# A change to a kernel

A Trainium2 kernel in raw Bass. Each change is traced through the code before it is run; then its result is given, and at the end why.

## The inputs

The reference program's inputs, by name, type and shape:

~~~text
x: float32 [32, 64, 256]
ctx_512: float32 [32, 1601, 64]
L0_xattn_Wq: float32 [256, 256]
L0_xattn_Wkv_expand: float32 [512, 64]
L0_xattn_Wout: float32 [256, 256]
L0_attn_Wq: float32 [256, 2048]
L0_attn_Wk: float32 [256, 512]
L0_attn_Wv: float32 [256, 512]
L0_attn_Wo: float32 [2048, 256]
L0_ffn_norm_w: float32 [256]
L0_ffn_w_gv: float32 [2048, 256]
L0_ffn_w_out: float32 [256, 1024]
~~~

## The kernel

This version passes the check below. Parts that the changes do not touch are left out, as marked.

~~~python
from contextlib import ExitStack
import numpy as np
import concourse.bass as bass
from concourse import mybir
F32 = mybir.dt.float32
F32R = mybir.dt.float32r
BF16 = mybir.dt.bfloat16
ALU = mybir.AluOpType
ACT = mybir.ActivationFunctionType
AX = mybir.AxisListType
ADD_ALL = bass.bass_isa.ReduceOp.add
P = 128
BATCH, SQ, D = 32, 64, 256
L = 64
ROWS = BATCH * SQ
TILES = ROWS // P
CT = 4
CHUNKS = TILES // CT
CR = CT * P
CB = CR // SQ
KD = D // P
XH, XD = 16, 16
OCT = 8
XV = XD + 1
AH, AG, AD = 16, 4, 128
PAIRS = AH // 2
GH = AH // AG
FH = 4 * D
FK = FH // P
HALF = FH // 2
EPS = 1e-5
QB = 127.0
# ... lines 33 to 40 stand in the diff
def build(nc, x, ctxT, x_wqT, x_wkT, x_wvT, x_woutT, a_wq, a_wk, a_wv, a_wo, f_norm, f_wgvT, f_woutT,
          c_ident, c_causal, c_cosq, c_cosk, out):
    es = ExitStack()
    with es:
        def sb(name, shape, dt=F32):
            return es.enter_context(nc.sbuf_tensor(name, shape, dt))
        def sem(name):
            return es.enter_context(nc.semaphore(name))
        xres = sb("xres", [P, TILES, D])
        ident = sb("ident", [P, P])
        ident_bf = sb("ident_bf", [P, P], BF16)
        causal = sb("causal", [P, SQ])
        cosq = sb("cosq", [P, SQ])
# ... lines 54 to 59 left out
        carrier = sb("carrier", [P, 4 + CHUNKS])
# ... lines 61 to 64 left out
        hT_hi = sb("hT_hi", [P, KD, CR], F32R)
        hT_lo = sb("hT_lo", [P, KD, CR], F32R)
        stage = sb("stage", [P, 2, PIECE])
        wq_hi = sb("wq_hi", [P, KD, AH * AD], F32R)
        wq_lo = sb("wq_lo", [P, KD, AH * AD], F32R)
        wkv_hi = sb("wkv_hi", [P, 2, KD, AG * AD], F32R)
        wkv_lo = sb("wkv_lo", [P, 2, KD, AG * AD], F32R)
        wo_hi = sb("wo_hi", [P, AH, D], F32R)
        wo_lo = sb("wo_lo", [P, AH, D], F32R)
# ... lines 74 to 78 left out
        small = sb("small", [P, 8, 16])
# ... lines 80 to 84 left out
        with ExitStack() as p1:
            def sb1(name, shape, dt=F32):
                return p1.enter_context(nc.sbuf_tensor(name, shape, dt))
# ... lines 88 to 99 left out
        with ExitStack() as p2:
            def sb2(name, shape, dt=F32):
                return p2.enter_context(nc.sbuf_tensor(name, shape, dt))
            kT = sb2("kT", [P, AG, CR])
            vpad = sb2("vpad", [P, 2, CT, AG * AD])
            oT_hi = sb2("oT_hi", [P, 2, GH, CR], F32R)
            oT_lo = sb2("oT_lo", [P, 2, GH, CR], F32R)
# ... lines 107 to 109 left out
        with ExitStack() as p3:
            def sb3(name, shape, dt=F32):
                return p3.enter_context(nc.sbuf_tensor(name, shape, dt))
# ... lines 113 to 116 left out
        psum = es.enter_context(nc.psum_tensor("psum", [P, 8, 512], F32))
# ... lines 118 to 124 left out
        s_norm = sem("norm_weights_loaded")
# ... lines 126 to 138 left out
        s_rstd = sem("rstd_ready")
# ... lines 140 to 164 left out
        p2_hn = sem("p2_rows_normalised")
        p2_hT = sem("p2_rows_transposed")
        p2_hi = sem("p2_hT_hi_ready")
        p2_lo = sem("p2_hT_lo_ready")
        p2_k = sem("p2_k_projected")
        p2_v = sem("p2_v_projected")
        p2_ke = sem("p2_k_in_sbuf")
        p2_ve = sem("p2_v_in_sbuf")
        p2_q = sem("p2_q_projected")
        p2_qe = sem("p2_q_in_sbuf")
        p2_sT = sem("p2_scoresT_ready")
        p2_se = sem("p2_scoresT_in_sbuf")
        p2_s = sem("p2_scores_ready")
        p2_mx = sem("p2_max_ready")
        p2_sh = sem("p2_scores_shifted")
        p2_e = sem("p2_exp_ready")
        p2_rs = sem("p2_sum_steps")
        p2_p = sem("p2_probs_ready")
        p2_pT = sem("p2_probs_transposed")
        p2_pe = sem("p2_probsT_in_sbuf")
        p2_o = sem("p2_pv_ready")
        p2_oh = sem("p2_oT_hi_ready")
        p2_ol = sem("p2_oT_lo_ready")
        p2_w = sem("p2_wo_head_done")
        p2_y = sem("p2_yT_ready")
        p2_ye = sem("p2_yT_in_sbuf")
        p2_yt = sem("p2_y_ready")
        p2_x = sem("p2_residual_updated")
# ... lines 193 to 196 left out
        p3_t = sem("p3_rows_rounded")
# ... lines 198 to 210 left out
        qT1 = qT_sb[:, :].rearrange("p (m r) -> p m r", m=KD)
        qT2 = qT_sb[:, :].rearrange("p (e b q) -> p e b q", e=2, b=CB)
        xwq_raw = pT_sb[:, 0, 0:KD * D].rearrange("p (k n) -> p k n", k=KD)
        sT_sb = sc_sb[:, 0, 0:CR]
        s2_sb = sc_sb[:, 0, CR:2 * CR]
        yT_sb = sc_sb[:, 1, :].rearrange("p (c r) -> p c r", c=KD)
        pT2 = pT_sb[:, :, :].rearrange("p g (t n) -> p g t n", t=CT)
        u_sb = hn
        ur_sb = stage[:, 0, :].rearrange("p (i d) -> p i d", i=2)
        ln_sb = stage[:, 1, :].rearrange("p (i d) -> p i d", i=2)
        def bank(i, n=1):
            return psum[:, i:i + n, :].rearrange("p b n -> p (b n)")
        def f32(ap):
# ... lines 224 to 229 stand in the diff
        def has(c, o):
            return not isinstance(c, int) or 0 <= c * CT + o < TILES
        def k_on_p(w):
            return w.rearrange("(k p) n -> p k n", p=P)
        gv_flat = f_wgvT.rearrange("(p k) n -> p (k n)", p=P)
# ... lines 235 to 238 left out
        att_pieces = [cols(wq_d, (wq_hi, wq_lo), k, n) for k in range(KD) for n in range(0, AH * AD, PIECE)]
        att_pieces += [cols(d, (wkv_hi[:, i], wkv_lo[:, i]), k, 0)
                       for i, d in enumerate((wk_d, wv_d)) for k in range(KD)]
# ... lines 242 to 248 left out
        def transpose(dst, src, idn):
            return nc.tensor.matmul(dst, src, idn, start=True, stop=True, is_transpose=True)
        block = es.enter_context(nc.Block())
        @block.sync
        def _(sp):
# ... lines 254 to 263 left out
            for c in range(CHUNKS):
# ... lines 265 to 267 left out
                for h in range(OCT):
                    rows = slice(h * XD, (h + 1) * XD)
# ... lines 270 to 277 left out
            sp.wait_ge(p1_x, TILES)
            sp.dma_start(norm_w[:, :], f_norm.to_broadcast([P, D])).then_inc(s_norm, 16)
            with sp.Fori(0, CHUNKS) as it:
                sp.wait_ge(p3_y, it * CT + CT)
                sp.dma_start(out_d[:, bass.ds(it * CT, CT), :],
                             xres[:, bass.ds(it * CT, CT), :]).then_inc(s_out, 16)
# ... lines 284 to 338 left out
        def _(act):
# ... lines 340 to 350 left out
            def k_front(c):
                act.wait_ge(p1_k, c + 1)
                nc.scalar.copy(kraw[:, :, :], bank(0, 2)).then_inc(p1_ke, 1)
            def h_front(c):
                act.wait_ge(p1_hT, c + 1)
                nc.scalar.copy(hT_hi[:, :, :], bank(2, 2)).then_inc(p1_hi, 1)
            def q_front(c):
                act.wait_ge(p1_q, c + 1)
                nc.scalar.mul(qT_sb[:, :], bank(2, 2), XD ** -0.5).then_inc(p1_qe, 1)
            def phase_1(it, more):
# ... lines 361 to 363 left out
                act.wait_ge(p1_kbd, (it + 1) * KD * OCT * 16)
# ... lines 365 to 372 left out
                def evacuate_probs(j):
                    act.wait_ge(p1_pT, it * CT + j + 1)
                    nc.scalar.copy(pT_sb[:, j % 2, :], bank(4, 2)).then_inc(p1_pe, 1)
                def evacuate_oT(j):
                    act.wait_ge(p1_oT, it * CT + j + 1)
                    nc.scalar.copy(xoT[:, :, :], psum[:, 7, D:2 * D]).then_inc(p1_oe, 1)
# ... lines 379 to 402 left out
            k_front(0)
            h_front(0)
            q_front(0)
            with act.Fori(0, CHUNKS - 1) as it:
                phase_1(it, True)
            phase_1(CHUNKS - 1, False)
            def h_front(c):
                act.wait_ge(p2_hT, c + 1)
                nc.scalar.copy(hT_hi[:, :, :], bank(0, 2)).then_inc(p2_hi, 1)
            def v_front(c, j):
# ... lines 413 to 471 stand in the diff
                def round_rows(o):
                    t = c * CT + o
                    act.wait_ge(p3_f, FACTORS * t + 2)
                    if has(c, o - 2):
                        act.wait_ge(p3_qT, t - 1)
                    nc.scalar.activation(ur_sb[:, o % 2, :], u_sb[:, o % U, :], ACT.Identity,
                                         bias=round_bias[:, 0:1],
                                         scale=rowf[:, (o - AHEAD) % U, INV:INV + 1]).then_inc(p3_t, 1)
# ... lines 480 to 486 left out
                def gate(o, h):
# ... lines 488 to 493 left out
                    nc.scalar.activation(silu[:, h, :], bank(2 * h), ACT.Silu,
                                         scale=rowf[:, (o - AHEAD) % U, WORTH:WORTH + 1]).then_inc(p3_sg, 1)
                def round_hidden(o):
                    t = c * CT + o
                    act.wait_ge(p3_f, FACTORS * (t + AHEAD) + 2)
# ... lines 499 to 528 left out
        def _(dve):
# ... lines 530 to 547 left out
            def chunk_stats(use, first, n):
                for j in range(CT):
                    nc.vector.bn_stats(bn[:, j, :], xres[:, first + j, :]).then_inc(s_stat, 1)
                dve.wait_ge(s_stat, n * 2 * CT + CT)
                nc.vector.memset(carrier[:, 0:1], 0.0)
                for j in range(CT):
                    nc.vector.bn_aggr(mv_c[:, j, :], bn[:, j, :]).then_inc(s_stat, 1)
                dve.wait_ge(s_stat, (n + 1) * 2 * CT)
                last = nc.vector.tensor_scalar(veps[:, use, bass.ds(first, CT)], mv_c[:, :, 1],
                                               1.0, EPS, ALU.mult, ALU.add)
                if use == 2:
                    nc.vector.tensor_scalar(veps[:, 3, bass.ds(first, CT)], mv_c[:, :, 1],
                                            1.0 + EPS, EPS * EPS, ALU.mult, ALU.add)
                nc.vector.tensor_scalar(mv[:, bass.ds(first, CT), :], mv_c[:, :, :],
                                        1.0, None, ALU.mult).then_inc(s_mv, 1)
            def normalise(use, it, done):
                for j in range(CT):
                    nc.vector.tensor_scalar(hn[:, j, :], xres[:, it * CT + j, :],
                                            mv[:, it * CT + j, 0:1], rstd[:, use, bass.ds(it * CT + j, 1)],
                                            ALU.subtract, ALU.mult).then_inc(done, 1)
            def per_head(ap, n):
                return ap.unsqueeze(2).to_broadcast([P, ap.shape[1], n])
            def low_half(hi_ready, lo_ready, banks, c):
                dve.wait_ge(hi_ready, c + 1)
                nc.vector.tensor_tensor(hT_lo[:, :, :].rearrange("p k r -> p (k r)"), bank(banks, 2),
                                        f32(hT_hi[:, :, :]).rearrange("p k r -> p (k r)"),
                                        ALU.subtract).then_inc(lo_ready, 1)
            def v_front(c):
                dve.wait_ge(p1_v, c + 1)
                for e in range(2):
                    rows = slice(e * SQ, (e + 1) * SQ)
                    last = nc.vector.tensor_copy(
                        vbd[rows, :, :, e, 0:XD],
                        psum[rows, 0:2, :].rearrange("p c (b g v) -> p (c b) g v", b=CB // 2, g=OCT))
                last.then_inc(p1_ve, 1)
            def phase_1(it, more):
                def softmax_shift(j):
                    n, i = it * CT + j, j % 2
                    s = sc_sb[:, i, :].rearrange("p (h k) -> p h k", h=XH)
                    ps = bank(2 * i, 2).rearrange("p (h k) -> p h k", h=XH)
# ... lines 588 to 595 left out
                def normalise_o(j):
# ... lines 597 to 601 left out
                    nc.vector.tensor_tensor(on_sb[:, i, :].rearrange("p (h v) -> p h v", h=XH),
                                            o[:, :, 0:XD], per_head(small[:, 2 + i, :], XD),
                                            ALU.mult).then_inc(p1_on, 1)
                def update_residual(j):
                    n = it * CT + j
                    dve.wait_ge(p1_y, n + 1)
                    nc.vector.tensor_tensor(xres[:, n, :], xres[:, n, :], psum[:, 7, 0:D],
                                            ALU.add).then_inc(p1_x, 1)
# ... lines 610 to 618 left out
                if more:
                    dve.wait_ge(s_rstd, 2 * it + 2)
# ... lines 621 to 635 left out
            dve.wait_ge(s_rstd, 1)
# ... lines 637 to 646 left out
            nc.vector.memset(vpad[0:SQ, 1, :, :], 0.0).then_inc(s_set_dve, 1)
            dve.wait_ge(s_tot, 1)
            nc.vector.tensor_reduce(wmean[:, :], wtot[:, :, :], AX.X, ALU.add).then_inc(s_set_dve, 1)
            dve.wait_ge(s_set_dve, 5)
            for i, n in enumerate((2 * FH * D, FH * D)):
                last = nc.vector.tensor_scalar(wscale[:, i:i + 1], wmean[:, i:i + 1], 1.0 / n, 1e-5,
                                               ALU.mult, ALU.max)
            last.then_inc(s_set_dve, 1)
            dve.wait_ge(s_set_dve, 6)
            nc.vector.reciprocal(winv[:, :], wscale[:, :]).then_inc(s_scale, 1)
            def per_batch(cos):
                return cos[:, :].unsqueeze(1).to_broadcast([P, CB, SQ])
# ... lines 659 to 666 stand in the diff
                    dve.wait_ge(s_rstd, c + o // CT + 2 * CHUNKS + 1)
                    if has(c, o - U):
                        dve.wait_ge(p3_t, t - U + 1)
                    nc.vector.tensor_scalar(u_sb[:, o % U, :], xres[:, t, :], mv[:, t, 0:1],
                                            rstd[:, 3, bass.ds(t, 1)], ALU.subtract,
                                            ALU.mult).then_inc(p3_n, 1)
                def rows_max(o):
                    t = c * CT + o
                    dve.wait_ge(p3_u, t + 1)
                    nc.vector.tensor_reduce(rowf[:, (o - AHEAD) % U, STEP:STEP + 1], u_sb[:, o % U, :],
                                            AX.X, ALU.max, apply_absolute_value=True).then_inc(p3_um, 1)
                def hidden(o, h):
# ... lines 679 to 682 left out
                    hs = slice(h * HALF, (h + 1) * HALF)
                    nc.vector.scalar_tensor_tensor(hid[:, o % 2, hs], bank(2 * h + 1),
                                                   rowf[:, (o - AHEAD) % U, WORTH:WORTH + 1],
                                                   silu[:, h, :], ALU.mult, ALU.mult).then_inc(p3_h, 1)
                def hidden_max(o, h):
                    t = c * CT + o
                    dve.wait_ge(p3_h, 2 * t + h + 1)
                    nc.vector.tensor_reduce(rowf[:, o % U, H0_MAX + h:H0_MAX + h + 1],
                                            hid[:, o % 2, h * HALF:(h + 1) * HALF],
                                            AX.X, ALU.max, apply_absolute_value=True).then_inc(p3_hm, 1)
                def finish(o):
# ... lines 694 to 696 left out
                    nc.vector.scalar_tensor_tensor(xres[:, t, :], psum[:, 7, 0:D],
                                                   rowf[:, o % U, WORTH + 1:WORTH + 2],
                                                   xres[:, t, :], ALU.mult, ALU.add).then_inc(p3_y, 1)
                for j in part:
                    n, f = c * CT + j, rowf[:, j % U, :]
                    rows, hid_rows = has(c, j + AHEAD), has(c, j)
# ... lines 703 to 719 left out
                    if not (rows or hid_rows):
                        continue
                    a, b = (0 if rows else 1), (2 if hid_rows else 1)
                    if rows:
                        dve.wait_ge(p3_um, n + AHEAD + 1)
                    if hid_rows:
                        dve.wait_ge(p3_mm, n + 1)
                    nc.vector.tensor_scalar(f[:, STEP + a:STEP + b], f[:, STEP + a:STEP + b], 1e-5, 1.0 / QB,
                                            ALU.max, ALU.mult).then_inc(p3_f, 1)
                    dve.wait_ge(p3_f, FACTORS * (n + AHEAD) + 1)
# ... lines 730 to 812 stand in the diff
            phase_3(CHUNKS - 1, steps(CHUNKS - 1))
        @block.tensor
        def _(pe):
            def three_passes(dst, w_hi, w_lo, m_hi, m_lo, k, nk=KD):
                nc.tensor.matmul(dst, w_hi, m_hi, start=k == 0, stop=False)
                nc.tensor.matmul(dst, w_lo, m_hi, start=False, stop=False)
                return nc.tensor.matmul(dst, w_hi, m_lo, start=False, stop=k == nk - 1)
            def transpose_rows(c, banks, normalised, done):
                for j in range(CT):
                    pe.wait_ge(normalised, c * CT + j + 1)
                    for k in range(KD):
                        last = transpose(psum[:, banks + k, j * P:(j + 1) * P], hn[:, j, k * P:(k + 1) * P],
                                         ident[:, :])
                last.then_inc(done, 1)
# ... lines 827 to 830 left out
            def k_front(c):
                pe.wait_ge(s_ctx, c * 16 + 16)
                for m in range(KD):
                    last = nc.tensor.matmul(bank(m), xwk[:, m * P:(m + 1) * P], ctx_c[:, :],
                                            start=True, stop=True)
                last.then_inc(p1_k, 1)
            def v_front(c):
                pe.wait_ge(p1_ke, c + 1)
                w_par = xwv[:, :].rearrange("p (g e v) -> p e g v", e=2, v=XD)
                for b in range(CB):
                    for e in range(2):
                        last = nc.tensor.matmul(
                            psum[e * SQ:(e + 1) * SQ, b // 4, (b % 4) * P:(b % 4 + 1) * P],
                            ctx_c[:, b * SQ:(b + 1) * SQ], w_par[:, e, :, :], start=True, stop=True,
                            skip_group_check=True)
                last.then_inc(p1_v, 1)
            def q_front(c):
                pe.wait_ge(p1_lo, c + 1)
                for m in range(KD):
                    ms = slice(m * P, (m + 1) * P)
# ... lines 851 to 854 left out
            def phase_1(it, more):
                def scores(j):
                    if j == 0:
                        pe.wait_ge(p1_qe, it + 1)
                        pe.wait_ge(p1_kbd, (it + 1) * KD * OCT * 16)
# ... lines 860 to 862 left out
                    for m in range(KD):
                        for e in range(2):
                            b = 2 * j + e
                            last = nc.tensor.matmul(
                                psum[e * SQ:(e + 1) * SQ, 2 * (j % 2) + m, :], qT1[:, m, b * SQ:(b + 1) * SQ],
                                kbd[:, m, b, :, :].rearrange("p h k -> p (h k)"), start=True, stop=True,
                                skip_group_check=True)
                    last.then_inc(p1_s, 1)
                def transpose_probs(j):
                    pe.wait_ge(p1_p, it * CT + j + 1)
                    if j >= 1:
                        pe.wait_ge(p1_pe, it * CT + j)
                    for g in range(OCT):
                        last = transpose(psum[:, 4 + g // 4, (g % 4) * P:(g % 4 + 1) * P],
                                         sc_sb[:, j % 2, g * P:(g + 1) * P], ident[:, :])
                    last.then_inc(p1_pT, 1)
                def attend(j):
                    pe.wait_ge(p1_pe, it * CT + j + 1)
                    for g in range(OCT):
                        for e in range(2):
                            b = 2 * j + e
                            last = nc.tensor.matmul(
                                psum[e * SQ:(e + 1) * SQ, 6, g * 2 * XV:(g + 1) * 2 * XV],
                                pT_sb[:, j % 2, g * P + e * SQ:g * P + (e + 1) * SQ],
                                vbd[:, b, g, :, :].rearrange("p e v -> p (e v)"), start=True, stop=True,
                                skip_group_check=True)
                    last.then_inc(p1_o, 1)
# ... lines 890 to 927 left out
                attend(3)
                project(2)
                if more:
# ... lines 931 to 933 left out
            k_front(0)
            transpose_rows(0, 2, p1_hn, p1_hT)
            v_front(0)
            q_front(0)
            with pe.Fori(0, CHUNKS - 1) as it:
# ... lines 939 to 1098 stand in the diff
                    t = c * CT + o
                    pe.wait_ge(p3_t, t + 1)
                    if has(c, o - 1):
                        pe.wait_ge(p3_qe, t)
                    for k in range(KD):
                        last = transpose(psum[:, 6, k * P:(k + 1) * P],
                                         ur_sb[:, o % 2, k * P:(k + 1) * P], ident[:, :])
                    last.then_inc(p3_qT, 1)
                def gate_value(o, h):
                    t = c * CT + o
                    if h == 0:
# ... lines 1110 to 1117 stand in the diff
                            last = nc.tensor.matmul(bank(b), uT_sb[:, o % 2, k * P:(k + 1) * P],
                                                    wgv[:, k, c0:c0 + HALF],
                                                    start=k == 0, stop=k == KD - 1)
                    last.then_inc(p3_gv, 1)
                def transpose_hidden(o):
                    t = c * CT + o
# ... lines 1124 to 1129 stand in the diff
                    last.then_inc(p3_hT, 1)
                def down(o):
                    t = c * CT + o
                    pe.wait_ge(p3_he, t + 1)
                    if has(c, o - 1):
                        pe.wait_ge(p3_y, t)
                    for k in range(FK):
                        last = nc.tensor.matmul(psum[:, 7, 0:D], hidT[:, o % 2, k * P:(k + 1) * P],
# ... lines 1138 to 1190 left out
~~~

## The check

Each version is built for the chip and then run in the instruction-level simulator with its race detector on. The run must end, and the outputs must be finite and agree with the reference within bounds. A version can fail by a data race, a semaphore race, a deadlock, NaN or inf, wrong values, a read of memory that it has not written, or a refusal by the build. The simulator fills memory that was never written with NaN and refuses most reads of bytes that still belong to an earlier tile.

## Change 1, to the kernel above

~~~diff
--- before.py
+++ after.py
@@ -33,8 +33,6 @@
 H0_MAX, H1_MAX, STEP, INV, WORTH = 0, 1, 2, 4, 6
 ROUND = 1.5 * 2.0 ** 23
 PIECE = 512
-K_BANK = (0, 1, 3, 0)
-V_BANK = (1, 3, 0, 1)
 U = 4
 AHEAD = 3
 FACTORS = 3
@@ -224,6 +222,16 @@
             return ap.bitcast(F32)
         x_d = x.rearrange("(t p) c -> p t c", p=P)
         out_d = out.rearrange("(t p) c -> p t c", p=P)
+        def attended(c, i, first):
+            if i < 2:
+                return [] if first else [(c - 1, AG - 1, 2 * (i % 2) + k) for k in range(2)]
+            return [(c, i // 2 - 1, 2 * (i % 2) + k) for k in range(2)]
+        def projected(c, i, first):
+            if i < 4 and first:
+                return [], []
+            b, g = (c - 1, AG - 2 + i // 2) if i < 4 else (c, i // 2 - 2)
+            h = GH * g + 2 * (i % 2)
+            return ([(b, h), (b, h + 1)], []) if i == 3 else ([(b, h)], [(b, h + 1)])
         def steps(c):
             peeled = isinstance(c, int)
             return range(-AHEAD - 1 if peeled and c == 0 else 0, CT + 2 if peeled and c == CHUNKS - 1 else CT)
@@ -413,59 +421,44 @@
                 act.wait_ge(p2_v, c * CT + j + 1)
                 for e in range(2):
                     rows = slice(e * SQ, (e + 1) * SQ)
-                    last = nc.scalar.copy(vpad[rows, e, j, :], psum[rows, V_BANK[j], :])
+                    last = nc.scalar.copy(vpad[rows, e, j, :], psum[rows, j % 2, :])
                 last.then_inc(p2_ve, 1)
-            def phase_2(it, more):
-                def softmax_and_probs(s):
-                    act.wait_ge(p2_sh, it * PAIRS + s + 1)
+            def evacuate_o(c, g, t):
+                act.wait_ge(p2_o, (c * AG + g) * CT + t + 1)
+                nc.scalar.copy(oT_hi[:, g % 2, :, t * P:(t + 1) * P].rearrange("p h (b q) -> p h b q", b=2),
+                               bank(4 + t % 2).rearrange("p (b h q) -> p h b q", b=2, h=GH)
+                               ).then_inc(p2_oh, 1)
+            def evacuate_yT(c):
+                act.wait_ge(p2_y, c + 1)
+                nc.scalar.copy(yT_sb[:, :, :], bank(6, 2)).then_inc(p2_ye, 1)
+            def phase_2(c, first, more):
+                for i in range(PAIRS):
+                    act.wait_ge(p2_sT, c * PAIRS + i + 1)
+                    nc.scalar.copy(sT_sb, bank(2)).then_inc(p2_se, 1)
+                    act.wait_ge(p2_sh, c * PAIRS + i + 1)
                     nc.scalar.activation(s2_sb, s2_sb, ACT.Exp).then_inc(p2_e, 1)
-                def evacuate_probs(s):
-                    act.wait_ge(p2_pT, it * PAIRS + s + 1)
-                    g, e = s // 2, s % 2
-                    nc.scalar.copy(pT2[:, g % 2, :, e * P:(e + 1) * P],
+                    if i == 3 and not first:
+                        evacuate_yT(c - 1)
+                    for b, g, t in attended(c, i, first):
+                        evacuate_o(b, g, t)
+                    act.wait_ge(p2_pT, c * PAIRS + i + 1)
+                    nc.scalar.copy(pT2[:, i // 2 % 2, :, (i % 2) * P:(i % 2 + 1) * P],
                                    bank(2).rearrange("p (t n) -> p t n", t=CT)).then_inc(p2_pe, 1)
-                def evacuate_o(g, t):
-                    act.wait_ge(p2_o, (it * AG + g) * CT + t + 1)
-                    nc.scalar.copy(oT_hi[:, g % 2, :, t * P:(t + 1) * P].rearrange("p h (b q) -> p h b q", b=2),
-                                   bank(4 + t % 2).rearrange("p (b h q) -> p h b q", b=2, h=GH)
-                                   ).then_inc(p2_oh, 1)
-                def evacuate_scores(s):
-                    act.wait_ge(p2_sT, it * PAIRS + s + 1)
-                    nc.scalar.copy(sT_sb, bank(2)).then_inc(p2_se, 1)
-                for s in range(PAIRS):
-                    g = s // 2 - 1
-                    if s >= 1:
-                        softmax_and_probs(s - 1)
-                    if s % 2 == 1 and g >= 0:
-                        evacuate_o(g, 2)
-                        evacuate_o(g, 3)
-                    if s >= 1:
-                        evacuate_probs(s - 1)
-                    evacuate_scores(s)
-                    if s % 2 == 0 and g >= 0:
-                        evacuate_o(g, 0)
-                        evacuate_o(g, 1)
-                softmax_and_probs(PAIRS - 1)
-                if more:
-                    h_front(it + 1)
-                evacuate_probs(PAIRS - 1)
-                for t in range(CT):
-                    evacuate_o(AG - 1, t)
-                if more:
-                    v_front(it + 1, 0)
-                    v_front(it + 1, 1)
-                act.wait_ge(p2_y, it + 1)
-                nc.scalar.copy(yT_sb[:, :, :], bank(6, 2)).then_inc(p2_ye, 1)
-                if more:
-                    v_front(it + 1, 2)
-                    v_front(it + 1, 3)
+                    if i < 2:
+                        v_front(c, 2 * i)
+                        v_front(c, 2 * i + 1)
+                    if i == PAIRS - 2 and more:
+                        h_front(c + 1)
             act.wait_ge(p1_x, TILES)
             h_front(0)
+            phase_2(0, True, True)
+            with act.Fori(1, CHUNKS - 1) as it:
+                phase_2(it, False, True)
+            phase_2(CHUNKS - 1, False, False)
             for j in range(CT):
-                v_front(0, j)
-            with act.Fori(0, CHUNKS - 1) as it:
-                phase_2(it, True)
-            phase_2(CHUNKS - 1, False)
+                evacuate_o(CHUNKS - 1, AG - 1, j)
+            evacuate_yT(CHUNKS - 1)
+            nc.scalar.preload_act_table(ACT.Silu)
             nc.scalar.preload_act_table(ACT.Silu)
             act.wait_ge(s_pieceused, N_ATT + N_MLP)
             def phase_3(c):
@@ -659,8 +652,71 @@
             def k_front(c, g):
                 dve.wait_ge(p2_k, c * AG + g + 1)
                 nc.vector.tensor_tensor(kT[:, g, :].rearrange("p (b k) -> p b k", b=CB),
-                                        bank(K_BANK[g]).rearrange("p (b k) -> p b k", b=CB),
+                                        bank(g % 2).rearrange("p (b k) -> p b k", b=CB),
                                         per_batch(cosk), ALU.mult).then_inc(p2_ke, 1)
+            def evacuate_q(c, h):
+                dve.wait_ge(p2_q, c * AH + h + 1)
+                nc.vector.tensor_tensor(qT2[:, h % 2, :, :],
+                                        bank(h % 2).rearrange("p (b k) -> p b k", b=CB),
+                                        per_batch(cosq), ALU.mult).then_inc(p2_qe, 1)
+            def o_low(c, g, t):
+                dve.wait_ge(p2_oh, (c * AG + g) * CT + t + 1)
+                def rows(ap):
+                    return ap[:, g % 2, :, t * P:(t + 1) * P].rearrange("p h (b q) -> p h b q", b=2)
+                nc.vector.tensor_tensor(rows(oT_lo),
+                                        bank(4 + t % 2).rearrange("p (b h q) -> p h b q", b=2, h=GH),
+                                        f32(rows(oT_hi)), ALU.subtract).then_inc(p2_ol, 1)
+            def update_residual(c, y_banks=6):
+                dve.wait_ge(p2_yt, c + 1)
+                for j in range(CT):
+                    n = c * CT + j
+                    nc.vector.tensor_tensor(xres[:, n, :], xres[:, n, :],
+                                            psum[:, y_banks + j // 2, (j % 2) * D:(j % 2 + 1) * D],
+                                            ALU.add).then_inc(p2_x, 1)
+                dve.wait_ge(p2_x, c * CT + CT)
+                nc.vector.memset(carrier[:, 2:3], 0.0)
+                chunk_stats(2, c * CT, c + 2 * CHUNKS)
+            def phase_2(c, first, more):
+                s = s2_sb.rearrange("p (b k) -> p b k", b=CB)
+                ps = bank(3).rearrange("p (b k) -> p b k", b=CB)
+                for i in range(PAIRS):
+                    n = c * PAIRS + i
+                    dve.wait_ge(p2_s, n + 1)
+                    nc.vector.tensor_reduce(small[:, 4, 0:CB], ps, AX.X, ALU.max).then_inc(p2_mx, 1)
+                    dve.wait_ge(p2_mx, n + 1)
+                    nc.vector.tensor_tensor(s, ps, per_head(small[:, 4, 0:CB], SQ),
+                                            ALU.subtract).then_inc(p2_sh, 1)
+                    if i < PAIRS - 1:
+                        evacuate_q(c, 2 * i + 2)
+                    elif more:
+                        k_front(c + 1, 0)
+                    dve.wait_ge(p2_e, n + 1)
+                    nc.vector.tensor_reduce(small[:, 5, 0:CB], s, AX.X, ALU.add).then_inc(p2_rs, 1)
+                    dve.wait_ge(p2_rs, 2 * n + 1)
+                    nc.vector.reciprocal(small[:, 6, 0:CB], small[:, 5, 0:CB]).then_inc(p2_rs, 1)
+                    dve.wait_ge(p2_rs, 2 * n + 2)
+                    nc.vector.tensor_tensor(s, s, per_head(small[:, 6, 0:CB], SQ),
+                                            ALU.mult).then_inc(p2_p, 1)
+                    weighted = attended(c, i, first)
+                    for b, g, t in weighted[:1]:
+                        o_low(b, g, t)
+                    if i < PAIRS - 1:
+                        evacuate_q(c, 2 * i + 3)
+                    elif more:
+                        k_front(c + 1, 1)
+                    for b, g, t in weighted[1:]:
+                        o_low(b, g, t)
+                    if i == 3 and not first:
+                        update_residual(c - 1)
+                    if more and i == PAIRS - 3:
+                        normalise(1, c + 1, p2_hn)
+                    if more and i == PAIRS - 2:
+                        low_half(p2_hi, p2_lo, 0, c + 1)
+                    if more and i == PAIRS - 1:
+                        k_front(c + 1, 2)
+                        k_front(c + 1, 3)
+                        evacuate_q(c + 1, 0)
+                        evacuate_q(c + 1, 1)
             def phase_3(c, part):
                 def centre_rows(o):
                     t = c * CT + o
@@ -730,83 +786,22 @@
                     nc.vector.reciprocal(f[:, INV + a:INV + b], f[:, STEP + a:STEP + b]).then_inc(p3_f, 1)
                     nc.vector.tensor_tensor(f[:, WORTH + a:WORTH + b], f[:, STEP + a:STEP + b],
                                             wscale[:, a:b], ALU.mult).then_inc(p3_f, 1)
-            def phase_2(it, more):
-                s = s2_sb.rearrange("p (b k) -> p b k", b=CB)
-                def softmax(i):
-                    n = it * PAIRS + i
-                    dve.wait_ge(p2_s, n + 1)
-                    ps = bank(3).rearrange("p (b k) -> p b k", b=CB)
-                    nc.vector.tensor_reduce(small[:, 4, 0:CB], ps, AX.X, ALU.max).then_inc(p2_mx, 1)
-                    dve.wait_ge(p2_mx, n + 1)
-                    nc.vector.tensor_tensor(s, ps, per_head(small[:, 4, 0:CB], SQ),
-                                            ALU.subtract).then_inc(p2_sh, 1)
-                    dve.wait_ge(p2_e, n + 1)
-                    nc.vector.tensor_reduce(small[:, 5, 0:CB], s, AX.X, ALU.add).then_inc(p2_rs, 1)
-                    dve.wait_ge(p2_rs, 2 * n + 1)
-                    nc.vector.reciprocal(small[:, 6, 0:CB], small[:, 5, 0:CB]).then_inc(p2_rs, 1)
-                    dve.wait_ge(p2_rs, 2 * n + 2)
-                    nc.vector.tensor_tensor(s, s, per_head(small[:, 6, 0:CB], SQ),
-                                            ALU.mult).then_inc(p2_p, 1)
-                def evacuate_q(h):
-                    dve.wait_ge(p2_q, it * AH + h + 1)
-                    nc.vector.tensor_tensor(qT2[:, h % 2, :, :],
-                                            bank(h % 2).rearrange("p (b k) -> p b k", b=CB),
-                                            per_batch(cosq), ALU.mult).then_inc(p2_qe, 1)
-                def o_low(g, t):
-                    dve.wait_ge(p2_oh, (it * AG + g) * CT + t + 1)
-                    def rows(ap):
-                        return ap[:, g % 2, :, t * P:(t + 1) * P].rearrange("p h (b q) -> p h b q", b=2)
-                    nc.vector.tensor_tensor(rows(oT_lo),
-                                            bank(4 + t % 2).rearrange("p (b h q) -> p h b q", b=2, h=GH),
-                                            f32(rows(oT_hi)), ALU.subtract).then_inc(p2_ol, 1)
-                for i in range(PAIRS):
-                    g = i // 2 - 1
-                    if i >= 1:
-                        softmax(i - 1)
-                    evacuate_q(2 * i)
-                    if i % 2 == 1 and g >= 0:
-                        o_low(g, 2)
-                        o_low(g, 3)
-                    evacuate_q(2 * i + 1)
-                    if i % 2 == 0 and g >= 0:
-                        o_low(g, 0)
-                        o_low(g, 1)
-                    if more and i == PAIRS - 2:
-                        dve.wait_ge(s_rstd, 2 * CHUNKS)
-                        normalise(1, it + 1, p2_hn)
-                softmax(PAIRS - 1)
-                if more:
-                    low_half(p2_hi, p2_lo, 0, it + 1)
-                    k_front(it + 1, 0)
-                    k_front(it + 1, 1)
-                o_low(AG - 1, 0)
-                o_low(AG - 1, 1)
-                if more:
-                    k_front(it + 1, 2)
-                o_low(AG - 1, 2)
-                o_low(AG - 1, 3)
-                if more:
-                    k_front(it + 1, 3)
-                if not more:
-                    dve.wait_ge(s_norm, 16)
-                    phase_3(0, range(-AHEAD - 1, 0))
-                dve.wait_ge(p2_yt, it + 1)
-                for j in range(CT):
-                    n = it * CT + j
-                    nc.vector.tensor_tensor(xres[:, n, :], xres[:, n, :],
-                                            psum[:, 2 + j // 2, (j % 2) * D:(j % 2 + 1) * D],
-                                            ALU.add).then_inc(p2_x, 1)
-                dve.wait_ge(p2_x, it * CT + CT)
-                nc.vector.memset(carrier[:, 2:3], 0.0)
-                chunk_stats(2, it * CT, it + 2 * CHUNKS)
             dve.wait_ge(s_rstd, 2 * CHUNKS)
             normalise(1, 0, p2_hn)
             low_half(p2_hi, p2_lo, 0, 0)
             for g in range(AG):
                 k_front(0, g)
-            with dve.Fori(0, CHUNKS - 1) as it:
-                phase_2(it, True)
-            phase_2(CHUNKS - 1, False)
+            evacuate_q(0, 0)
+            evacuate_q(0, 1)
+            phase_2(0, True, True)
+            with dve.Fori(1, CHUNKS - 1) as it:
+                phase_2(it, False, True)
+            phase_2(CHUNKS - 1, False, False)
+            for j in range(CT):
+                o_low(CHUNKS - 1, AG - 1, j)
+            dve.wait_ge(s_norm, 16)
+            phase_3(0, range(-AHEAD - 1, 0))
+            update_residual(CHUNKS - 1, y_banks=4)
             phase_3(0, range(0, CT))
             with dve.Fori(1, CHUNKS - 1) as it:
                 phase_3(it, steps(it))
@@ -939,160 +934,141 @@
                 phase_1(it, True)
             phase_1(CHUNKS - 1, False)
             def k_front(c, g):
+                if g >= 2:
+                    pe.wait_ge(p2_ke, c * AG + g - 1)
+                else:
+                    pe.wait_ge(p2_lo, c + 1)
                 gs = slice(g * AD, (g + 1) * AD)
                 for k in range(KD):
-                    last = three_passes(bank(K_BANK[g]), wkv_hi[:, 0, k, gs], wkv_lo[:, 0, k, gs],
+                    last = three_passes(bank(g % 2), wkv_hi[:, 0, k, gs], wkv_lo[:, 0, k, gs],
                                         hT_hi[:, k, :], hT_lo[:, k, :], k)
                 last.then_inc(p2_k, 1)
             def v_front(c, j):
+                pe.wait_ge(p2_qe, c * AH + j + 3)
                 rs = slice(j * P, (j + 1) * P)
                 for k in range(KD):
-                    last = three_passes(bank(V_BANK[j]), hT_hi[:, k, rs], hT_lo[:, k, rs],
+                    last = three_passes(bank(j % 2), hT_hi[:, k, rs], hT_lo[:, k, rs],
                                         wkv_hi[:, 1, k, :], wkv_lo[:, 1, k, :], k)
                 last.then_inc(p2_v, 1)
-            def phase_2(it, more):
-                def project_q(h):
-                    if h == 0:
-                        pe.wait_ge(p2_ve, it * CT + CT)
-                    elif h >= 2:
-                        pe.wait_ge(p2_qe, it * AH + h - 1)
-                    hs = slice(h * AD, (h + 1) * AD)
-                    for k in range(KD):
-                        last = three_passes(bank(h % 2), wq_hi[:, k, hs], wq_lo[:, k, hs],
-                                            hT_hi[:, k, :], hT_lo[:, k, :], k)
-                    last.then_inc(p2_q, 1)
-                def scoresT(i):
-                    pe.wait_ge(p2_qe, it * AH + 2 * i + 2)
-                    if i == 0:
-                        pe.wait_ge(p2_ke, it * AG + AG)
-                    else:
-                        pe.wait_ge(p2_pe, it * PAIRS + i)
+            def project_q(c, h):
+                if h < 2:
+                    pe.wait_ge(p2_ke, c * AG + h + 3)
+                elif 4 <= h < 8:
+                    pe.wait_ge(p2_ve, c * CT + h - 3)
+                else:
+                    pe.wait_ge(p2_qe, c * AH + h - 1)
+                hs = slice(h * AD, (h + 1) * AD)
+                for k in range(KD):
+                    last = three_passes(bank(h % 2), wq_hi[:, k, hs], wq_lo[:, k, hs],
+                                        hT_hi[:, k, :], hT_lo[:, k, :], k)
+                last.then_inc(p2_q, 1)
+            def attend(c, g, t):
+                pe.wait_ge(p2_pe, c * PAIRS + 2 * g + 2)
+                if g == 0 and t == 0:
+                    pe.wait_ge(p2_ve, c * CT + CT)
+                if t >= 2 or g >= 1:
+                    pe.wait_ge(p2_ol, (c * AG + g) * CT + t - 1)
+                for e in range(2):
+                    last = nc.tensor.matmul(psum[:, 4 + t % 2, e * 2 * P:(e + 1) * 2 * P],
+                                            vpad[:, e, t, g * AD:(g + 1) * AD], pT2[:, g % 2, t, :],
+                                            start=True, stop=True, skip_group_check=True)
+                last.then_inc(p2_o, 1)
+            def project_o(c, h):
+                g = h // GH
+                pe.wait_ge(p2_ol, (c * AG + g) * CT + CT)
+                for m in range(KD):
+                    ms = slice(m * P, (m + 1) * P)
+                    last = three_passes(bank(6 + m), wo_hi[:, h, ms], wo_lo[:, h, ms],
+                                        oT_hi[:, g % 2, h % GH, :], oT_lo[:, g % 2, h % GH, :], h, AH)
+                if h == AH - 1:
+                    last.then_inc(p2_y, 1)
+            def transpose_y(c, y_banks=6):
+                pe.wait_ge(p2_ye, c + 1)
+                for j in range(CT):
+                    for m in range(KD):
+                        last = transpose(psum[:, y_banks + j // 2, (j % 2) * D + m * P:(j % 2) * D + (m + 1) * P],
+                                         yT_sb[:, m, j * P:(j + 1) * P], ident[:, :])
+                last.then_inc(p2_yt, 1)
+            def phase_2(c, first, more):
+                for i in range(PAIRS):
+                    n = c * PAIRS + i
+                    early, late = projected(c, i, first)
+                    pe.wait_ge(p2_qe, c * AH + 2 * i + 2)
+                    if not (first and i == 0):
+                        pe.wait_ge(p2_pe, n)
                     for b in range(CB):
                         last = nc.tensor.matmul(
                             psum[(b % 2) * SQ:(b % 2 + 1) * SQ, 2, (b // 2) * P:(b // 2 + 1) * P],
                             kT[:, i // 2, b * SQ:(b + 1) * SQ], qT2[:, :, b, :], start=True, stop=True,
                             skip_group_check=True)
                     last.then_inc(p2_sT, 1)
-                def transpose_scores(i):
-                    pe.wait_ge(p2_se, it * PAIRS + i + 1)
+                    if i == 4 and not first:
+                        pe.wait_ge(p2_x, c * CT)
+                    for b, h in early:
+                        project_o(b, h)
+                    fill = not early
+                    if fill:
+                        project_q(c, 2 * i + 2)
+                    pe.wait_ge(p2_se, n + 1)
                     for j in range(CT):
                         last = transpose(psum[:, 3, j * P:(j + 1) * P], sT_sb[:, j * P:(j + 1) * P],
                                          ident[:, :])
                     last.then_inc(p2_s, 1)
-                def transpose_probs(i):
-                    pe.wait_ge(p2_p, it * PAIRS + i + 1)
+                    if i == PAIRS - 1 and more:
+                        k_front(c + 1, 0)
+                    elif i < PAIRS - 1 and not fill:
+                        project_q(c, 2 * i + 2)
+                    for b, g, t in attended(c, i, first):
+                        attend(b, g, t)
+                    if i == PAIRS - 1 and more:
+                        k_front(c + 1, 1)
+                    elif i < PAIRS - 1:
+                        project_q(c, 2 * i + 3)
+                    if i < 2 and first:
+                        v_front(c, 2 * i)
+                        v_front(c, 2 * i + 1)
+                    pe.wait_ge(p2_p, n + 1)
                     for j in range(CT):
                         last = transpose(psum[:, 2, j * P:(j + 1) * P], s2_sb[:, j * P:(j + 1) * P],
                                          ident[:, :])
                     last.then_inc(p2_pT, 1)
-                def attend(g, t):
-                    pe.wait_ge(p2_pe, it * PAIRS + 2 * g + 2)
-                    if t >= 2 or g >= 1:
-                        pe.wait_ge(p2_ol, (it * AG + g) * CT + t - 1)
-                    for e in range(2):
-                        last = nc.tensor.matmul(psum[:, 4 + t % 2, e * 2 * P:(e + 1) * 2 * P],
-                                                vpad[:, e, t, g * AD:(g + 1) * AD], pT2[:, g % 2, t, :],
-                                                start=True, stop=True, skip_group_check=True)
-                    last.then_inc(p2_o, 1)
-                def project_o(h):
-                    g = h // GH
-                    pe.wait_ge(p2_ol, (it * AG + g) * CT + CT)
-                    for c in range(KD):
-                        cs = slice(c * P, (c + 1) * P)
-                        last = three_passes(bank(6 + c), wo_hi[:, h, cs], wo_lo[:, h, cs],
-                                            oT_hi[:, g % 2, h % GH, :], oT_lo[:, g % 2, h % GH, :], h, AH)
-                    return last
-                for i in range(PAIRS):
-                    g = i // 2 - 1
-                    project_q(2 * i)
-                    if i % 2 == 1 and g >= 0:
-                        attend(g, 2)
-                        attend(g, 3)
-                    project_q(2 * i + 1)
-                    if i % 2 == 0 and g >= 1:
-                        project_o(GH * (g - 1) + 2)
-                    if i >= 1:
-                        transpose_probs(i - 1)
-                    if i % 2 == 0:
-                        if g >= 1:
-                            project_o(GH * (g - 1) + 3)
-                        scoresT(i)
-                        if g >= 0:
-                            attend(g, 0)
-                            attend(g, 1)
-                        transpose_scores(i)
-                    else:
-                        if g >= 0:
-                            project_o(GH * g)
-                        scoresT(i)
-                        if g >= 0:
-                            project_o(GH * g + 1)
-                        transpose_scores(i)
-                g = AG - 1
-                if more:
-                    pe.wait_ge(p2_qe, it * AH + AH)
-                    transpose_rows(it + 1, 0, p2_hn, p2_hT)
-                project_o(GH * (g - 1) + 2)
-                transpose_probs(PAIRS - 1)
-                project_o(GH * (g - 1) + 3)
-                if more:
-                    pe.wait_ge(p2_lo, it + 2)
-                    k_front(it + 1, 0)
-                    k_front(it + 1, 1)
-                attend(g, 0)
-                attend(g, 1)
-                if more:
-                    k_front(it + 1, 2)
-                attend(g, 2)
-                attend(g, 3)
-                if more:
-                    pe.wait_ge(p2_ke, (it + 1) * AG + 1)
-                    k_front(it + 1, 3)
-                project_o(GH * g)
-                if more:
-                    pe.wait_ge(p2_ke, (it + 1) * AG + 2)
-                    v_front(it + 1, 0)
-                project_o(GH * g + 1)
-                if more:
-                    pe.wait_ge(p2_ke, (it + 1) * AG + 3)
-                    v_front(it + 1, 1)
-                project_o(GH * g + 2)
-                last = project_o(GH * g + 3)
-                last.then_inc(p2_y, 1)
-                if more:
-                    pe.wait_ge(p2_ke, (it + 1) * AG + 4)
-                    v_front(it + 1, 2)
-                    pe.wait_ge(p2_ve, (it + 1) * CT + 1)
-                    v_front(it + 1, 3)
-                pe.wait_ge(p2_ye, it + 1)
-                if more:
-                    pe.wait_ge(p2_ve, (it + 1) * CT + 2)
-                for j in range(CT):
-                    for c in range(KD):
-                        last = transpose(psum[:, 2 + j // 2, (j % 2) * D + c * P:(j % 2) * D + (c + 1) * P],
-                                         yT_sb[:, c, j * P:(j + 1) * P], ident[:, :])
-                last.then_inc(p2_yt, 1)
+                    if i < 2 and not first:
+                        v_front(c, 2 * i)
+                        v_front(c, 2 * i + 1)
+                    if i == 3 and not first:
+                        transpose_y(c - 1)
+                    if i == PAIRS - 2 and more:
+                        pe.wait_ge(p2_qe, c * AH + AH)
+                        transpose_rows(c + 1, 0, p2_hn, p2_hT)
+                    if i == PAIRS - 1 and more:
+                        k_front(c + 1, 2)
+                        k_front(c + 1, 3)
+                        project_q(c + 1, 0)
+                        project_q(c + 1, 1)
+                    for b, h in late:
+                        project_o(b, h)
             pe.wait_ge(s_pieceused, N_ATT)
             pe.wait_ge(s_set_dve, 4)
             pe.wait_ge(p1_x, TILES)
             transpose_rows(0, 0, p2_hn, p2_hT)
-            pe.wait_ge(p2_lo, 1)
-            k_front(0, 0)
-            k_front(0, 1)
-            k_front(0, 2)
-            pe.wait_ge(p2_ke, 1)
-            k_front(0, 3)
-            pe.wait_ge(p2_ke, 2)
-            v_front(0, 0)
-            pe.wait_ge(p2_ke, 3)
-            v_front(0, 1)
-            pe.wait_ge(p2_ke, 4)
-            v_front(0, 2)
-            pe.wait_ge(p2_ve, 1)
-            v_front(0, 3)
-            with pe.Fori(0, CHUNKS - 1) as it:
-                phase_2(it, True)
-            phase_2(CHUNKS - 1, False)
+            for g in range(AG):
+                k_front(0, g)
+            project_q(0, 0)
+            project_q(0, 1)
+            phase_2(0, True, True)
+            with pe.Fori(1, CHUNKS - 1) as it:
+                phase_2(it, False, True)
+            phase_2(CHUNKS - 1, False, False)
+            c, g, h = CHUNKS - 1, AG - 1, GH * (AG - 2)
+            project_o(c, h)
+            attend(c, g, 0)
+            attend(c, g, 1)
+            project_o(c, h + 1)
+            attend(c, g, 2)
+            attend(c, g, 3)
+            for h in range(h + 2, AH):
+                project_o(c, h)
+            transpose_y(c, y_banks=4)
             pe.wait_ge(s_pieceused, N_ATT + N_MLP)
             def phase_3(c):
                 def transpose_rounded_rows(o):
@@ -1110,8 +1086,6 @@
                         pe.wait_ge(p3_qe, t + 1)
                     if has(c, o - 1):
                         pe.wait_ge(p3_h, 2 * t + h - 1)
-                    elif h == 1:
-                        pe.wait_ge(p2_x, TILES)
                     for b, c0 in ((2 * h, FH), (2 * h + 1, 0)):
                         c0 += h * HALF
                         for k in range(KD):
@@ -1124,6 +1098,8 @@
                     pe.wait_ge(p3_t2, t + 1)
                     if has(c, o - 1):
                         pe.wait_ge(p3_he, t)
+                    else:
+                        pe.wait_ge(p2_x, TILES)
                     for k in range(FK):
                         last = transpose(psum[:, 4 + k // 4, (k % 4) * P:(k % 4 + 1) * P],
                                          hidr[:, o % 2, k * P:(k + 1) * P], ident[:, :])
~~~

### Trace

1. Hunks in order.
 - Constants: `K_BANK`, `V_BANK` go.
 - Helpers: `attended` and `projected` map step i to (chunk, group, tile) and heads.
 - ACT: V from bank j % 2; `phase_2(c, first, more)`, the previous chunk's last group and y carried in; a tail; a second `preload_act_table`.
 - DVE: K from bank g % 2; phase 2 rebuilt; `update_residual(c, y_banks=6)`; the s_rstd wait inside the loop goes, and the s_norm wait moves to the tail.
 - PE: waits move into `k_front`, `v_front`, `project_q`; y goes to banks 6,7, or 4,5 in the tail.
 - Phase 3: the p2_x wait moves from `gate_value` h == 1 to `transpose_hidden`.

2. Helper tables, CHUNKS = 2048/128/4 = 4, PAIRS = 8. `attended`: i=0 gives (c-1,3,t0-1), i=1 (c-1,3,t2-3), i=2 (c,0,t0-1), up to i=7 (c,2,t2-3). `projected`: i=0 heads 8;9 of c-1, i=1 10;11, i=2 12;13, i=3 14,15 both early, i=4 0;1 of c, i=7 6;7. The PE tail does 8, 9, then 10 to 15. All 16 heads run once per chunk in order, so `start=k == 0` falls on head 0 and `h == AH - 1` raises p2_y once. The loop covers it=1,2 and c=3 is peeled; c-1 is never negative.

3. Are banks 0,1 safe with K, Q, V and the row transposes sharing them? k0,k1 wait `p2_lo >= c + 1`, which DVE raises after reading banks 0,1, and ACT's `h_front` precedes that. k2 waits p2_ke +1, k3 +2. q0 waits +3 and q1 +4. q2, q3 wait p2_qe 1, 2. v0 waits qe 3 (q2, bank 0), v1 qe 4 (q3, bank 1). q4, q5 wait p2_ve 1, 2. v2 and v3 wait qe 5, 6; q6, q7 wait ve 3, 4; q8 waits qe 7, which is q6. The row transposes at i=6 wait `c * AH + AH`, after q14 and q15 are evacuated. Every reuse names the bank's last reader.

4. `scoresT` lost its p2_ke wait. Who orders kT? `project_q(c, 1)` waits `c * AG + h + 3`, which for h=1 is all four K groups, earlier on the same queue. In the other direction, k3 of c+1 overwrites kT[:,3]; its PE product is issued after scoresT of i=7, and matmuls complete in program order, so DVE's wait on p2_k covers the read. The write of qT2 by evacuate_q(2i+2) waits p2_q of a product issued after the scores of step i.

5. Banks 4,5: `attend` with g=0, t<2 skips the p2_ol wait. For c=1 the prior users are (0,3,2) and (0,3,3). At i=2 PE runs early `project_o(0, 12)` first, waiting p2_ol (0*4+3)*4+4 = 16, which is t3 of that group. The bank is drained. For c=0 the phase 1 occupants are covered by `pe.wait_ge(p1_x, TILES)`. For g=1, t=0 the wait is count +3, i.e. t2 of g0. ACT and DVE both read a bank, but o_low waits p2_oh.

6. oT slots by g % 2: g0 of c is written at i=2 after `p2_o` of attend(c,0,0), issued after late head 11 of i=1, the last slot 0 read. g1 at i=4 follows heads 12-15. g2 at i=6 follows heads 0-3. g3 at next i=0 follows late head 7. pT2 slot 1 is rewritten at i=2, after (c-1,3,t3) at i=1. vpad tile j: v0, v1 come after attend(c-1,3,0..1) within i=0, v2, v3 likewise at i=1; attend(c,0,0) waits `p2_ve >= c * CT + CT`. These orders hold through p2_v and p2_o.

7. y path for c=1: head 15 of chunk 0 at i=3 raises p2_y to 1; ACT copies after its Exp and raises p2_ye; PE transposes after the probs into 6,7; DVE waits p2_yt >= 1 and adds. At i=4 PE waits `p2_x >= c * CT` = 4 before head 0 opens banks 6,7, which the four adds meet. yT_sb lies in sc_sb[:,1], apart from sT_sb and s2_sb in [:,0].

8. Can the queues deadlock? Step i=0, first: PE scores, q2, wait p2_se, score transposes, q3, v0, v1, wait p2_p. v1 needs qe 4; DVE does max, shift, q2, waits p2_e, p2_p, q3. ACT has passed Exp with nothing attended. It closes. Step i=3, middle: ACT waits p2_y before evacuating O; PE issues heads 14 and 15 before the score transposes, both needing only i=1's o_low. DVE's p2_yt wait follows its own p2_p. Step i=6: DVE ends waiting p2_hi, ACT needs p2_hT, PE needs qe 16 and p2_hn; DVE gave these at i=6 and i=5. Step i=7: k0 and k1 are both issued before PE's p2_p wait, and DVE takes k0 before p2_e. k2, k3, q0, q1 follow in the same order on both queues.

9. Banks 2,3: next scoresT waits `p2_pe, n`; PE has waited p2_se before the probs and p2_p before the next transpose into bank 3, past DVE's shift. s2_sb is rewritten only after a later p2_s. hT_hi is overwritten at i=6 after p2_hT, issued past q15 and v3; hT_lo follows by p2_hi.

10. DVE same-engine reads: max, sum and reciprocal keep their waits, and residual to stats keeps `p2_x >= c * CT + CT`. The dropped s_rstd wait is still made once, before `normalise(1, 0, p2_hn)`, at 2*CHUNKS. chunk_stats' n = c + 2*CHUNKS stays in sequence.

11. Tail: transpose_y into 4,5 follows head 12's wait on all o_low. Phase 3 writes bank 6 after PE's p2_ye wait; 0,1 after qe 16; 2 after attend's p2_pe; 3 after p2_p. Only 4,5 remain under DVE's adds, and `transpose_hidden(0)` of chunk 0 takes the else branch, `pe.wait_ge(p2_x, TILES)`. DVE posts that before `phase_3(0, range(0, CT))`, and its prelude is placed after all o_low, as far as the printed lines show free of PE's tail. Operands stay legal: one PSUM input per DVE instruction, and no GpSimd or DMA access to PSUM is added. The second table preload only repeats the first.

12. The gates on MLP weight loads over phase 2 memory are in left-out lines; nothing printed contradicts them. The riskiest new access is attend(c,0,0) into bank 4 without its own wait, closed by head 12's `pe.wait_ge(p2_ol, (c * AG + g) * CT + CT)`. No fault was found, so a pass is forecast, with the unseen gates as remaining doubt.

Verdict before the run: it passes the check (chance of passing: 85 in 100).

### Result

The version passed the check.

## Why change 1 passed

A near version failed with a data race:

~~~text
PsumBankConflict: PSUM bank conflict (core 0): PE WRITE(psum) and the earlier DVE READ(psum) both use PSUM bank 6, partitions 0-31, and nothing orders them: the earlier instruction is DVE instruction #631 and engine PE is only synchronized with DVE instructions through #618.
Prior Instruction I-2563 : DVE TensorTensor out=[dt.float32@xres_set+3328:[[4096, 128], [1, 256]]] in=[dt.float32@xres_set+3328:[[4096, 128], [1, 256]], dt.float32@psum_set+3328:[[4096, 128], [1, 256]]] op=AluOpType.add  update:S[p2_residual_updated]++1
[cut]
~~~

From that version to this one:

~~~diff
--- before.py
+++ after.py
@@ -667,10 +667,10 @@
                                         bank(4 + t % 2).rearrange("p (b h q) -> p h b q", b=2, h=GH),
                                         f32(rows(oT_hi)), ALU.subtract).then_inc(p2_ol, 1)
-            def update_residual(c):
+            def update_residual(c, y_banks=6):
                 dve.wait_ge(p2_yt, c + 1)
                 for j in range(CT):
                     n = c * CT + j
                     nc.vector.tensor_tensor(xres[:, n, :], xres[:, n, :],
-                                            psum[:, 6 + j // 2, (j % 2) * D:(j % 2 + 1) * D],
+                                            psum[:, y_banks + j // 2, (j % 2) * D:(j % 2 + 1) * D],
                                             ALU.add).then_inc(p2_x, 1)
                 dve.wait_ge(p2_x, c * CT + CT)
@@ -802,5 +802,5 @@
             dve.wait_ge(s_norm, 16)
             phase_3(0, range(-AHEAD - 1, 0))
-            update_residual(CHUNKS - 1)
+            update_residual(CHUNKS - 1, y_banks=4)
             phase_3(0, range(0, CT))
             with dve.Fori(1, CHUNKS - 1) as it:
@@ -983,9 +983,9 @@
                 if h == AH - 1:
                     last.then_inc(p2_y, 1)
-            def transpose_y(c):
+            def transpose_y(c, y_banks=6):
                 pe.wait_ge(p2_ye, c + 1)
                 for j in range(CT):
                     for m in range(KD):
-                        last = transpose(psum[:, 6 + j // 2, (j % 2) * D + m * P:(j % 2) * D + (m + 1) * P],
+                        last = transpose(psum[:, y_banks + j // 2, (j % 2) * D + m * P:(j % 2) * D + (m + 1) * P],
                                          yT_sb[:, m, j * P:(j + 1) * P], ident[:, :])
                 last.then_inc(p2_yt, 1)
@@ -1069,5 +1069,5 @@
             for h in range(h + 2, AH):
                 project_o(c, h)
-            transpose_y(c)
+            transpose_y(c, y_banks=4)
             pe.wait_ge(s_pieceused, N_ATT + N_MLP)
             def phase_3(c):
@@ -1087,6 +1087,4 @@
                     if has(c, o - 1):
                         pe.wait_ge(p3_h, 2 * t + h - 1)
-                    elif h == 1:
-                        pe.wait_ge(p2_x, TILES)
                     for b, c0 in ((2 * h, FH), (2 * h + 1, 0)):
                         c0 += h * HALF
@@ -1101,4 +1099,6 @@
                     if has(c, o - 1):
                         pe.wait_ge(p3_he, t)
+                    else:
+                        pe.wait_ge(p2_x, TILES)
                     for k in range(FK):
                         last = transpose(psum[:, 4 + k // 4, (k % 4) * P:(k % 4 + 1) * P],
~~~

The weakest point is the hand-over of the last chunk's y to phase 3. Its four adds in `update_residual(CHUNKS - 1, y_banks=4)` read PSUM while PE may already begin phase 3. `transpose_rounded_rows` writes bank 6 after `pe.wait_ge(p3_t, t + 1)` alone, for t = 0, and p3_t says nothing about those adds.

In the near version y stood in banks 6 and 7. The add in the message reads psum offset 3328 = 6*512 + 256 and updates xres offset 3328 = 13*256, so it is tile 13, j = 1, in bank 6. PE was synchronised only through DVE #618, while the add is #631. The PE writer is cut from the message; it is likely the transpose of the rounded rows. The only `pe.wait_ge(p2_x, TILES)` stood in `gate_value`, h == 1, after that transpose.

This version puts the last chunk's y in banks 4 and 5, whose first phase 3 writer is `transpose_hidden(0)`. The wait moved there, into its `else` branch. Filling banks 4 and 5 is itself safe, since `project_o` of head 12 waits for every `o_low`. In the kernel before the change y used banks 2 and 3, and `gate_value` waited at h == 1, where bank 2 is first written. The bank rule is the PSUM page's and the message's; the ordering comes from the code.

On a chip. No chip run of this version is shown, and a pass in the simulator leaves that open.

The trace in hindsight. The forecast was right. Step 11 decided it: it found that only banks 4 and 5 remain under the adds, that bank 6 is freed by the p2_ye wait, and that `transpose_hidden(0)` takes the `pe.wait_ge(p2_x, TILES)` branch. Step 12 named `attend(c,0,0)` on bank 4 as the riskiest access; its closing wait holds, and 16 recounts correctly, but the near run failed at the y hand-over instead. Step 11's remark on DVE's prelude and step 12's on the weight loads rested on left-out lines; the pass settles both for the simulator only.

To carry over. When a result is moved to other PSUM banks at the end of a phase, find the next phase's first writer of exactly those banks and check that a wait for the last reader stands before it, since a wait at a later writer leaves the earlier one exposed.
